# A change to a kernel

A Trainium2 kernel in raw Bass. Each change is traced through the code before it is run; then its result is given, and at the end why.

## The inputs

From the reference program:

~~~python
kernel_name = 'mk_decoder_postln_d2_seqx_r8_83b1b7'
~~~

The reference program's inputs, by name, type and shape:

~~~text
x: float32 [8, 128, 512]
ctx_4096: float32 [8, 128, 512]
L0_attn_Wq: float32 [512, 512]
L0_attn_bq: float32 [512]
L0_attn_Wk: float32 [512, 512]
L0_attn_bk: float32 [512]
L0_attn_Wv: float32 [512, 512]
L0_attn_bv: float32 [512]
L0_attn_Wo: float32 [512, 512]
L0_attn_bo: float32 [512]
L0_ffn_base_W: float32 [512, 512]
L0_ffn_gate_W: float32 [28, 512]
L0_ffn_lora_A: float32 [28, 8, 512]
L0_ffn_lora_B: float32 [28, 512, 8]
L1_attn_Wqkv: float32 [1536, 512]
L1_attn_q_ln_w: float32 [512]
L1_attn_q_ln_b: float32 [512]
L1_attn_k_ln_w: float32 [512]
L1_attn_k_ln_b: float32 [512]
L1_attn_Wout: float32 [512, 512]
L1_xattn_Wq: float32 [1536, 512]
L1_xattn_Wk: float32 [384, 512]
L1_xattn_Wv: float32 [384, 512]
L1_xattn_Wo: float32 [512, 1536]
L1_ffn_A: float32 [8, 16, 512]
L1_ffn_B: float32 [8, 512, 16]
L1_ffn_Wr: float32 [8, 512]
L1_ffn_br: float32 [8]
~~~

## The kernel

This version passes the check below. Parts that the changes do not touch are left out, as marked.

~~~python
from contextlib import ExitStack
import numpy as np
import concourse.bass as bass
from concourse import mybir
F32 = mybir.dt.float32
F32R = mybir.dt.float32r
ALU = mybir.AluOpType
ACT = mybir.ActivationFunctionType
AX = mybir.AxisListType.X
P = 128
B, L, D = 8, 128, 512
KT = D // P
SLOTS = 2
TRIPS = B // SLOTS
LAYERS = 6
H, HD = 32, 16
HT = P // HD
PAD = 2 * HD
CH = 4
NCH = H // CH
XH, XKV, XD = 16, 4, 96
XG = XH // XKV
WIDE, NARROW = 64, 32
XT = 2 * L
TOPK = int(2 * np.log(L))
NE, ER = 28, 8
GH = NE // 2
LH, LR = 8, 16
EPS = 1e-5
GONE = -3.0e38
PICKED = -1.0e38
TANK = 4608
PIECE = 512
def shape_constants():
# ... lines 35 to 41 left out
    inv1 = np.concatenate([weight * cos_e(t, ck), 2 * cos_e(t, sk)], 1).T / L
    inv2 = np.concatenate([-weight * sin_e(t, ck), 2 * sin_e(t, sk)], 1).T / L
    ctx_even = same.copy()
    ctx_even[L - 1, 0] += L
    odd = np.arange(1, 2 * L, 2)[: L // 2]
    ang = lambda n: 2 * np.pi * np.outer(n, odd) / (2 * L)
    lag_odd = np.concatenate([np.cos(ang(t)), np.sin(ang(t))], 1)
    full = np.arange(2 * L)
    co, so = np.cos(ang(full)), np.sin(ang(full))
    hold = lambda m: np.concatenate([m[: L - 1], m[L - 1:].sum(0, keepdims=True)], 0)
    ctx_odd = np.concatenate([hold(co), hold(so)], 1)
    ctx_odd_swap = np.concatenate([hold(so), hold(co)], 1)
    oute1 = np.concatenate([weight * cos_e(t, ck), 2 * cos_e(t, sk)], 1).T / (2 * L)
    oute2 = np.concatenate([weight * sin_e(t, ck), -2 * sin_e(t, sk)], 1).T / (2 * L)
    outo1 = np.concatenate([2 * np.cos(ang(t)), 2 * np.cos(ang(t))], 1).T / (2 * L)
    outo2 = np.concatenate([2 * np.sin(ang(t)), -2 * np.sin(ang(t))], 1).T / (2 * L)
    tables = [same, ctx_even, swap, ctx_odd, ctx_odd_swap, lag_odd, inv1, inv2, oute1, oute2, outo1, outo2]
    dft = np.stack(tables, 1).astype(np.float32)
    slopes = (1.0 / np.power(2.0, np.arange(1, H + 1, dtype=np.float32) * (8.0 / H))).astype(np.float64)
    rel = t[None, :] - t[:, None]
    causal = rel <= 0
    masks = np.stack([np.eye(P), np.where(causal, 0.0, -1e30), np.where(causal, rel, -1e36)], 1)
    even_odd = np.concatenate([np.arange(e, HT, 2) for e in range(HT // CH)])
    head_rows = (np.arange(P)[:, None] // HD == even_odd[None, :]).astype(np.float32)
    neg_scale = np.stack([np.full(H, -1.0 / np.sqrt(HD)), -slopes], 0)
    row_head = np.arange(KT)[None, :] * HT + np.arange(P)[:, None] // HD
    q_scale = (1.0 / np.sqrt(HD)) / slopes[row_head]
    small = np.concatenate([head_rows, np.broadcast_to(neg_scale.reshape(1, -1), (P, 2 * H)), q_scale], 1)
    return {
        "dft": dft, "masks": masks.astype(np.float32),
        "small": np.ascontiguousarray(small.astype(np.float32)),
    }, [float(s) for s in slopes]
def nth(trip, per_trip, j, before=0):
    return trip * per_trip + (j + before)
def decoder(nc, a, out, slopes):
    A0, AC, MOE, A1, XA, FF = range(LAYERS)
    TURNED = {A0: 0, MOE: 1, A1: 2, XA: 3, FF: 4}
    es = ExitStack()
    with es:
        def sb(name, shape, dt=F32):
            return es.enter_context(nc.sbuf_tensor(name, shape, dt))
        def sem(name):
            return es.enter_context(nc.semaphore(name))
        def per_slot(name):
            return [sem(f"{name}{s}") for s in range(SLOTS)]
        both = range(SLOTS)
        NG = NE + NE * ER
        NX, NKV = XH * XD, XKV * XD
        NXO = NX // P
        NL = LH * LR + LH
        WORDS = 32832
        wr = sb("wr", [P, WORDS], F32R)
        def region(at, k, n, parts=P):
            hi = wr[0:parts, at:at + k * n].rearrange("p (k n) -> p k n", k=k)
            lo = wr[0:parts, at + k * n:at + 2 * k * n].rearrange("p (k n) -> p k n", k=k)
            return hi, lo
        LOW, HIGH = 0, 16384
        AT_Q0, AT_O0 = LOW, LOW + 3 * 2 * KT * D
        AT_GL = HIGH
        AT_BASE = AT_GL + 2 * KT * NG
        AT_LB = AT_BASE + 2 * KT * D
        AT_QKV1 = LOW
        AT_O1 = AT_QKV1 + 2 * KT * 3 * D
        AT_XQ = HIGH
        AT_XK = AT_XQ + 2 * KT * NX
        AT_AL = AT_XK + 2 * KT * NKV
        AT_XV = LOW
        AT_XO = AT_XV + 2 * KT * NKV
        AT_BL = AT_XO + 2 * NXO * D
        w_qkv0 = [region(AT_Q0 + i * 2 * KT * D, KT, D) for i in range(3)]
        w_o0 = region(AT_O0, KT, D)
        w_gl, w_base = region(AT_GL, KT, NG), region(AT_BASE, KT, D)
        w_lb = region(AT_LB, 2, D, GH * ER)
# ... lines 115 to 131 left out
        xin = [sb(f"xin{s}", [P, D]) for s in both]
        xres = [sb(f"xres{s}", [P, D]) for s in both]
        cin = [sb(f"cin{s}", [P, D]) for s in both]
        tank = [sb(f"tank{s}", [P, TANK]) for s in both]
        st = [sb(f"stats{s}", [P, 160]) for s in both]
# ... lines 137 to 141 left out
        bank = [[es.enter_context(nc.psum_tensor(f"bank{s}_{i}", [P, 512], F32)) for i in range(4)] for s in both]
        between = [nc.dram_tensor(f"between{i}", (B, L, D), F32, kind="Internal").ap() for i in range(2)]
        def view(s, at, n, parts=P):
            return tank[s][0:parts, at:at + n]
# ... lines 146 to 152 left out
        def values_of(s, e):
            return vv[s].rearrange("p (h x) -> p h x", x=2 * PAD)[:, :, e * (PAD + HD):e * (PAD + HD) + HD]
        def every_other(ap, e):
            return ap.rearrange("p (h e d) -> p h e d", e=2, d=HD)[:, :, e, :]
# ... lines 157 to 179 left out
        dve_step = sem("dve_step")
# ... lines 181 to 189 left out
        ln_var = per_slot("ln_var")
        ln_rstd = per_slot("ln_rstd")
        x_ready = per_slot("x_ready")
        qk0_psum = sem("qk0_psum")
        qk0_ready = sem("qk0_ready")
# ... lines 195 to 237 left out
        xk_psum = sem("xk_psum")
        xk_ready = sem("xk_ready")
        xv_psum = per_slot("xv_psum")
        xv_ready = per_slot("xv_ready")
        xq_psum = per_slot("xq_psum")
        xq_ready = per_slot("xq_ready")
        xqT_psum = per_slot("xqT_psum")
        xqT_ready = per_slot("xqT_ready")
        xs_psum = per_slot("xs_psum")
        xmax_ready = per_slot("xmax_ready")
        xp_ready = per_slot("xp_ready")
        xpn_ready = per_slot("xpn_ready")
        xpT_psum = per_slot("xpT_psum")
        xpT_ready = per_slot("xpT_ready")
        xo_psum = per_slot("xo_psum")
        xo_hi = per_slot("xo_hi")
        xo_ready = per_slot("xo_ready")
        FREE = len(raw)
        PIECES_A0 = 2 * TRIPS
        PIECES_MOE = PIECES_A0 + 2
        PIECES_A1 = PIECES_MOE + 4 * TRIPS
        PIECES_XQ = PIECES_A1 + 4 * TRIPS
        PIECES_XV = PIECES_XQ + KT
        PIECES_XO = PIECES_XV + NXO
        PIECES_FF = PIECES_XO + KT + 1
        BN, MV, RSTD, SHIFT = slice(0, 6), slice(6, 8), slice(8, 9), slice(9, 10)
        QKBN, QKMV, QKRSTD = slice(12, 24), slice(24, 28), slice(28, 30)
        NEGMAX, ROWMAX, ROWSUM = slice(32, 64), slice(64, 96), slice(96, 128)
        LAGNEG, LAGSUM = slice(128, 132), slice(132, 136)
        TOP2 = slice(136, 144)
        ONE_A, ONE_B, ONE_C = slice(144, 145), slice(145, 146), slice(146, 147)
        EIGHT = slice(148, 156)
        def seq(trip, y, j=1):
            return nth(trip, 1, j, y * TRIPS)
        def turned(trip, y, ahead=0):
            return nth(trip, 1, 1 + ahead, TURNED[y] * TRIPS)
        def one_of(trip):
            return nth(trip, 1, 1)
        def heads_of(c):
            first = c * CH // HT * HT + c % (HT // CH)
            return range(first, first + HT - HT // CH + 1, HT // CH)
        def head_columns(at, c):
            h = heads_of(c)
            return slice(at.start + h.start, at.start + h.stop, h.step)
        def chunk(trip, l, j):
            return nth(trip, NCH, j, l * TRIPS * NCH)
        def attn(trip, l):
            return nth(trip, 1, 1, l * TRIPS)
        def mix(trip, y):
            return nth(trip, 1, 1, TRIPS if y == FF else 0)
        def f32(ap):
            return ap.bitcast(F32)
        def tiles(ap, k=KT):
            return ap.rearrange("p (k t) -> p k t", k=k)
        def tile_of(name, at, n, trip):
            count = -(-n // PIECE)
            w = n // count
            return [(a[name][:, bass.ds(trip, 1), j * w:(j + 1) * w].rearrange("p k n -> p (k n)"), w, P,
                     trip * n + (at + j * w), KT * n) for j in range(count)]
        def all_tiles(name, at, k, n, parts=P):
            return [(a[name][:, i, :], n, parts, at + i * n, k * n) for i in range(k)]
        def pieces_during_A0(trip):
            return tile_of("w_gl", AT_GL, NG, trip) + tile_of("w_base", AT_BASE, D, trip)
        def pieces_after_A0():
            return all_tiles("w_lb", AT_LB, 2, D, GH * ER)
        def pieces_during_AC(trip):
            return tile_of("w_qkv1", AT_QKV1, 3 * D, trip) + tile_of("w_o1", AT_O1, D, trip)
        def pieces_during_A1(trip):
            return tile_of("w_xq", AT_XQ, NX, trip) + tile_of("w_xk", AT_XK, NKV, trip)
        def pieces_from_A1():
            return (all_tiles("w_xv", AT_XV, KT, NKV) + all_tiles("w_xo", AT_XO, NXO, D)
                    + all_tiles("w_al", AT_AL, KT, NL) + all_tiles("w_bl", AT_BL, 1, D))
        block = es.enter_context(nc.Block())
        @block.sync
        def _(sp):
            def row(src, b):
                return src[bass.ds(b, 1)].rearrange("b p d -> (b p) d")
            def load_x(src, b, s):
                sp.dma_start(xin[s][:, :], row(src, b)).then_inc(x_loaded[s], 16)
            def load_residual(src, b, s):
                sp.dma_start(xres[s][:, :], row(src, b)).then_inc(r_loaded[s], 16)
            def fetch(pieces, trip, per_trip, before, which):
                for p, (src, n, parts, _, _) in list(enumerate(pieces))[which]:
                    sp.wait_ge(w_split, nth(trip, per_trip, FREE + p - 1, before))
                    hold()
                    sp.dma_start(raw[p % 2][0:parts, 0:n], src).then_inc(raw_loaded[p % 2], 16)
            def load_context(src, b, s):
                sp.dma_start(cin[s][:, :], row(src, b)).then_inc(c_loaded[s], 16)
            def hold():
                sp.nop(nofuse=True)
            def x_used(y, trip, s):
                if y == AC:
                    sp.wait_ge(xf_psum[s], one_of(trip))
                else:
                    sp.wait_ge(xT_psum[s], turned(trip, y))
                hold()
            def context_used(y, trip, s):
                if y == AC:
                    sp.wait_ge(ctxf_psum[s], nth(trip, 4, 4))
                else:
                    sp.wait_ge(xqT_psum[s], nth(trip, XKV, XKV))
                hold()
            def store(y, trip, s):
                sp.wait_ge(x_ready[s], seq(trip, y))
                dst = out if y == FF else between[y % 2]
                sp.dma_start(row(dst, trip * SLOTS + s), xres[s][:, :]).then_inc(stored[s], 16)
            for s in both:
                load_x(a["x"], s, s)
# ... lines 346 to 359 left out
            def trips_on(y, t, n):
                return (y + 1, t + n - TRIPS) if isinstance(t, int) and t + n >= TRIPS else (y, t + n)
            def source(y):
                return a["x"] if y == A0 else between[(y - 1) % 2]
            def fetch_during(y, t, which):
                if y in during:
                    pieces, per_trip, before = during[y]
                    fetch(pieces(t), t, per_trip, before, which)
            def load_x_after(y1, t1, y2, t2, s):
                if y2 < LAYERS:
                    x_used(y1, t1, s)
                    load_x(source(y2), t2 * SLOTS + s, s)
# ... lines 372 to 415 left out
            for s in both:
                sp.wait_ge(stored[s], 16 + 16 * LAYERS * TRIPS)
        @block.tensor
        def _(pe):
            mm = nc.tensor.matmul
            def mm3(dst, lhs, rhs, start, stop):
                mm(dst, lhs[1], rhs[0], start=start, stop=False)
                mm(dst, lhs[0], rhs[1], start=False, stop=False)
                return mm(dst, lhs[0], rhs[0], start=False, stop=stop)
            def pair(w, *at):
                return w[0][at], w[1][at]
            ALL = slice(None)
            def xT(s, k):
                return hTh[:, k, s, 1, :], hTl[:, k, s, 1, :]
            def x_to_features(trip, s, y, ahead, b):
                pe.wait_ge(x_loaded[s], nth(trip, 16, 16 + 16 * ahead, 16 * y * TRIPS))
                for m in range(KT):
                    ins = nc.tensor.transpose(bank[s][b][:, m * P:(m + 1) * P], xin[s][:, m * P:(m + 1) * P], ident)
                ins.then_inc(xT_psum[s], 1)
# ... lines 435 to 446 left out
            def v_first(trip, s):
                pe.wait_ge(w0_ready, 2 + 3)
                for k in range(KT):
                    ins = mm3(bank[s][2][:, :], xT(s, k), pair(w_qkv0[2], ALL, k), k == 0, k == KT - 1)
                ins.then_inc(v0_psum[s], 1)
            def project_second(trip, s, i, tiles_of=range(KT)):
                if i == 0:
                    pe.wait_ge(xT_ready[s], turned(trip, A1))
                for k in tiles_of:
                    ins = mm3(bank[s][i][:, :], xT(s, k), pair(w_qkv1, ALL, k, slice(i * D, (i + 1) * D)), k == 0, k == KT - 1)
                if KT - 1 in tiles_of:
                    ins.then_inc(proj_psum[s], 1)
            def normed_to_features(trip, s):
                pe.wait_ge(qkn_ready[s], one_of(trip))
                for i in (1, 0):
                    for m in range(KT):
                        ins = nc.tensor.transpose(bank[s][i][:, m * P:(m + 1) * P], pp[s][i][:, m * P:(m + 1) * P], ident)
                    ins.then_inc(qkT_psum[s], 1)
            def scores(trip, s, l, c):
                pe.wait_ge(kM_ready[s], chunk(trip, l, c + 1))
                if c == 0 and l == 1:
                    pe.wait_ge(qT_ready[s], one_of(trip))
                if c >= 2:
                    pe.wait_ge(max_ready[s], chunk(trip, l, c - 1))
                m = c * CH // HT
                mm(bank[s][c % 2][:, :], qT[s][:, m * P:(m + 1) * P], kM[s], start=True, stop=True
                   ).then_inc(scores_psum[s], 1)
# ... lines 474 to 482 left out
            def weigh_values(trip, s, l, c):
                pe.wait_ge(probsT_ready[s], chunk(trip, l, c + 1))
                m, e = c // 2, c % 2
                for j, h in enumerate(heads_of(c)):
                    ins = mm(bank[s][3][j * PAD:(j + 1) * PAD, m * P:(m + 1) * P], vv[s][:, h * PAD:(h + 1) * PAD],
                             pT[s][c % 2][:, j * P:(j + 1) * P], start=e == 0, stop=e == 1)
                ins.then_inc(pv_done[s], 1)
            def sums_to_features(trip, s, l):
                pe.wait_ge(sums_ready[s], nth(trip, 2, 2, 2 * l * TRIPS))
                for m in range(KT):
                    ins = nc.tensor.transpose(bank[s][0][:, m * P:(m + 1) * P], sums[s][:, m * P:(m + 1) * P], ident)
                ins.then_inc(sumsT_psum[s], 1)
            def attention_out(trip, s, l):
                pe.wait_ge(oT_ready[s], attn(trip, l))
                if l == 0:
                    pe.wait_ge(w0_ready, 2 + 4)
                w = (w_o0, w_o1)[l]
                for k in range(KT):
                    ins = mm3(bank[s][3][:, :], (hTh[:, k, s, 0, :], hTl[:, k, s, 0, :]), pair(w, ALL, k), k == 0, k == KT - 1)
                ins.then_inc(branch_psum[s], 1)
            def context_spectra(trip, s, part):
                for i in (2 * part, 2 * part + 1):
                    if part == 1:
                        pe.wait_ge(cross_ready[s], one_of(trip))
                    mm(bank[s][(2, 0, 1, 3)[i]][:, :], (DC, DCS, DO, DOS)[i], cin[s][:, :], start=True, stop=True
                       ).then_inc(ctxf_psum[s], 1)
            def x_spectrum(trip, s):
                pe.wait_ge(x_loaded[s], nth(trip, 16, 16, 16 * AC * TRIPS))
                pe.wait_ge(ln_var[s], seq(trip, AC, 0))
                mm(bank[s][3][:, :], DX, xin[s][:, :], start=True, stop=True).then_inc(xf_psum[s], 1)
            def correlation(trip, s):
                pe.wait_ge(cross_ready[s], one_of(trip))
                for m in range(KT):
                    mm(bank[s][2][:, m * P:(m + 1) * P], pr[s][0][:, m * P:(m + 1) * P], I1, start=True, stop=False)
                    ins = mm(bank[s][2][:, m * P:(m + 1) * P], pr[s][1][:, m * P:(m + 1) * P], I2, start=False, stop=True)
                ins.then_inc(corr_psum[s], 1)
            def lag_weights_to_lags(trip, s):
                pe.wait_ge(lagw_ready[s], one_of(trip))
                for m in range(KT):
                    ins = nc.tensor.transpose(bank[s][0][:, m * P:(m + 1) * P], pr[s][0][:, m * P:(m + 1) * P], ident)
                ins.then_inc(lagwT_psum[s], 1)
            def lag_spectrum(trip, s):
                pe.wait_ge(lagwT_ready[s], one_of(trip))
                pe.wait_ge(ctxf_ready[s], nth(trip, 4, 4))
                mm(bank[s][3][:, :], DX, pr[s][1], start=True, stop=True).then_inc(lagf_psum[s], 1)
                mm(bank[s][0][:, :], DL, pr[s][1], start=True, stop=True).then_inc(lagf_psum[s], 1)
            def shifted_sum(trip, s):
                for i, (t, src) in enumerate(((E1, lagv[s]), (E2, lage[s]), (O1, pr[s][0]), (O2, pr[s][1]))):
                    if i % 2 == 0:
                        pe.wait_ge(shift_ready[s], nth(trip, 2, i // 2 + 1))
                    ins = mm(bank[s][1][:, :], t, src, start=i == 0, stop=i == 3)
                ins.then_inc(branch_psum[s], 1)
            def gates_and_rank(trip, s):
                pe.wait_ge(xT_ready[s], turned(trip, MOE))
                for k in range(KT):
                    ins = mm3(bank[s][0][:, 0:NG], xT(s, k), pair(w_gl, ALL, k), k == 0, k == KT - 1)
                ins.then_inc(mix_psum[s], 1)
            def base(trip, s):
                pe.wait_ge(ln_var[s], seq(trip, MOE, 0))
                for k in range(KT):
                    mm3(bank[s][3][:, :], xT(s, k), pair(w_base, ALL, k), k == 0, False)
            def gated_to_rank(trip, s):
                pe.wait_ge(mixed_ready[s], mix(trip, MOE))
                n = GH * ER
                for i in range(2):
                    ins = nc.tensor.transpose(bank[s][2][0:n, i * P:(i + 1) * P], hg[s][:, i * n:(i + 1) * n], ident)
                ins.then_inc(mixedT_psum[s], 1)
            def experts_out(trip, s):
                pe.wait_ge(mixedT_ready[s], mix(trip, MOE))
                for i in range(2):
                    lhs = hTh[0:GH * ER, i, s, 0, :], hTl[0:GH * ER, i, s, 0, :]
                    ins = mm3(bank[s][3][:, :], lhs, pair(w_lb, ALL, i), False, i == 1)
                ins.then_inc(branch_psum[s], 1)
# ... lines 556 to 582 left out
            def cross_qT(trip, s, g):
                pe.wait_ge(xq_ready[s], nth(trip, XKV, g + 1))
                for j in range(XG):
                    ins = nc.tensor.transpose(bank[s][2][0:XD, j * P:(j + 1) * P], xq[s][:, j * XD:(j + 1) * XD], ident)
                ins.then_inc(xqT_psum[s], 1)
# ... lines 588 to 598 left out
            def cross_probsT(trip, s, g):
                for i in range(2):
                    pe.wait_ge(xpn_ready[s], nth(trip, 2 * XKV, 2 * g + i + 1))
                    for j in range(4):
                        at = (4 * i + j) * P
                        ins = nc.tensor.transpose(bank[s][i][:, j * P:(j + 1) * P], xp[s][:, at:at + P], ident)
                    ins.then_inc(xpT_psum[s], 1)
# ... lines 606 to 625 left out
            def routes_and_low(trip, s):
                pe.wait_ge(xT_ready[s], turned(trip, FF))
                for k in range(KT):
                    ins = mm3(bank[s][0][:, 0:NL], xT(s, k), pair(w_al, ALL, k), k == 0, k == KT - 1)
                ins.then_inc(mix_psum[s], 1)
            def low_to_rank(trip, s):
                pe.wait_ge(mixed_ready[s], mix(trip, FF))
                nc.tensor.transpose(bank[s][2][:, 0:P], low[s], ident).then_inc(mixedT_psum[s], 1)
            def heads_out(trip, s):
                pe.wait_ge(mixedT_ready[s], mix(trip, FF))
                mm3(bank[s][3][:, :], (hTh[:, 0, s, 0, :], hTl[:, 0, s, 0, :]), pair(w_bl, ALL, 0), True, True).then_inc(branch_psum[s], 1)
            def each(step, trip, *args):
                for s in both:
                    step(trip, s, *args)
            def self_attention(trip, l, next_x):
# ... lines 641 to 647 left out
                for s in both:
                    sums_to_features(trip, s, l)
                    weigh_values(trip, s, l, NCH - 1)
                if next_x is not None:
                    each(x_to_features, trip, next_x, 1, 1)
                each(attention_out, trip, l)
            def first_layer(trip, more):
                q_k_first(trip)
                v_first(trip, 0)
                each(scores, trip, 0, 0)
                v_first(trip, 1)
                self_attention(trip, 0, A0 if more else None)
            def last_layer(trip, more):
                each(routes_and_low, trip)
                if more:
                    each(x_to_features, trip, FF, 1, 1)
                each(low_to_rank, trip)
                each(heads_out, trip)
# ... lines 666 to 701 left out
                scores(trip, 1, 1, 0)
                self_attention(trip, 1, A1)
            pe.wait_ge(w_split, FREE + PIECES_XQ)
            with pe.Fori(0, TRIPS) as trip:
                each(cross_q, trip, 0)
                cross_keys(trip)
                pe.wait_ge(w_split, FREE + PIECES_XV)
                each(cross_kept_values, trip, 0)
                each(cross_qT, trip, 0)
                each(cross_kept_values, trip, 1)
                for g in range(XKV):
                    each(cross_scores, trip, g)
                    if g + 1 < XKV:
                        each(cross_q, trip, g + 1)
                    else:
                        each(x_to_features, trip, XA, 1, 2)
                    if g > 0:
                        each(cross_out, trip, g - 1)
                    each(cross_probsT, trip, g)
                    for s in both:
                        if g + 1 < XKV:
                            cross_qT(trip, s, g + 1)
                        cross_values(trip, s, g)
                each(cross_out, trip, XKV - 1)
            pe.wait_ge(w_split, FREE + PIECES_FF)
            with pe.Fori(0, TRIPS - 1) as trip:
                last_layer(trip, True)
            last_layer(TRIPS - 1, False)
        @block.scalar
        def _(act):
            av = nc.scalar.activation
            copy = nc.scalar.copy
            def xT_split(trip, s, y, ahead, b):
                act.wait_ge(xT_psum[s], turned(trip, y, ahead))
                copy(hTh[:, :, s, 1, :], tiles(bank[s][b][:, :])).then_inc(xT_hi[s], 1)
            def norm_x(y, trip, s):
                act.wait_ge(ln_rstd[s], nth(trip, 2, 2, 2 * y * TRIPS))
                av(xres[s][:, :], xres[s][:, :], ACT.Identity, bias=st[s][:, SHIFT], scale=st[s][:, RSTD]).then_inc(x_ready[s], 1)
            def close_layer(y, trip):
                for s in both:
                    norm_x(y, trip, s)
            def qT_second(trip, s):
                act.wait_ge(qkT_psum[s], nth(trip, 2, 2))
                for m in range(KT):
                    ins = av(qT[s][:, m * P:(m + 1) * P], bank[s][0][:, m * P:(m + 1) * P], ACT.Identity,
                             bias=cols[:, 3, m:m + 1], scale=cols[:, 2, m:m + 1])
                ins.then_inc(qT_ready[s], 1)
            def probs(trip, s, l, c):
                act.wait_ge(max_ready[s], chunk(trip, l, c + 1))
                for j, h in enumerate(heads_of(c)):
                    blockp = pp[s][c % 2][:, j * P:(j + 1) * P]
                    ins = av(blockp, blockp, ACT.Exp, bias=st[s][:, NEGMAX.start + h:NEGMAX.start + h + 1],
                             scale=(HD ** -0.5 if l == 0 else slopes[h]),
                             accum_out=st[s][:, ROWSUM.start + h:ROWSUM.start + h + 1])
                ins.then_inc(probs_ready[s], 1)
            def repeat_sums(trip, s, l):
                act.wait_ge(sums_ready[s], nth(trip, 2, 1, 2 * l * TRIPS))
                copy(sums[s].rearrange("p (h d) -> p h d", h=H), st[s][:, ROWSUM].unsqueeze(2).broadcast_to([P, H, HD])
                     ).then_inc(sums_ready[s], 1)
            def sumsT(trip, s, l):
                act.wait_ge(sumsT_psum[s], attn(trip, l))
                copy(sums[s], bank[s][0][:, :]).then_inc(sumsT_ready[s], 1)
            def oT_split(trip, s, l):
                act.wait_ge(heads_ready[s], attn(trip, l))
                copy(hTh[:, :, s, 0, :], tiles(hd[s])).then_inc(oT_hi[s], 1)
            def context_spectra(trip, s, part):
                for i in (2 * part, 2 * part + 1):
                    act.wait_ge(ctxf_psum[s], nth(trip, 4, i + 1))
                    copy(spec[s][i], bank[s][(2, 0, 1, 3)[i]][:, :]).then_inc(ctxf_ready[s], 1)
            def lag_exp(trip, s):
                act.wait_ge(lagmax_ready[s], one_of(trip))
                for m in range(KT):
                    ins = av(lage[s][:, m * P:(m + 1) * P], bank[s][2][:, m * P:(m + 1) * P], ACT.Exp,
                             bias=st[s][:, LAGNEG.start + m:LAGNEG.start + m + 1], scale=1.0)
                ins.then_inc(lagexp_ready[s], 1)
            def lag_weightsT(trip, s):
                act.wait_ge(lagwT_psum[s], one_of(trip))
                copy(pr[s][1], bank[s][0][:, :]).then_inc(lagwT_ready[s], 1)
            def gate_exp(trip, s):
                act.wait_ge(mixmax_ready[s], mix(trip, MOE))
                av(gates[s][:, 2, 0:NE], gates[s][:, 0, 0:NE], ACT.Exp, bias=st[s][:, ONE_A], scale=1.0
                   ).then_inc(mixexp_ready[s], 1)
            def gated_split(trip, s):
                act.wait_ge(mixedT_psum[s], mix(trip, MOE))
                copy(hTh[0:GH * ER, 0:2, s, 0, :], tiles(bank[s][2][0:GH * ER, 0:2 * P], 2)).then_inc(mixedT_hi[s], 1)
            def context_split(trip, s):
                act.wait_ge(c_loaded[s], nth(trip, 16, 16, 16 * TRIPS))
                act.wait_ge(branch_psum[s], seq(trip, XA, 0))
                copy(hTh[:, :, s, 0, :], tiles(cin[s][:, :])).then_inc(cT_hi[s], 1)
            def cross_keys(trip):
                for i in range(NKV // P):
                    act.wait_ge(xk_psum, nth(trip, NKV // P, i + 1))
                    for tile, row, g, first, n in places:
                        for s in both:
# ... lines 796 to 799 left out
            def cross_kept_values(trip, s, n):
                act.wait_ge(xv_psum[s], nth(trip, 2, n + 1))
                t = 1 - n
                copy(xv[s][:, t * NKV:(t + 1) * NKV], bank[s][3][:, 0:NKV]).then_inc(xv_ready[s], 1)
            def cross_q(trip, s, g):
                act.wait_ge(xq_psum[s], nth(trip, XKV, g + 1))
                if g == 0:
                    act.wait_ge(cT_ready[s], one_of(trip))
                copy(xq[s], bank[s][2][:, 0:XG * XD]).then_inc(xq_ready[s], 1)
            def cross_probs(trip, s, g):
                for i in range(2):
                    act.wait_ge(xmax_ready[s], nth(trip, 2 * XKV, 2 * g + i + 1))
                    for j in range(2):
                        h = 2 * i + j
# ... lines 814 to 817 left out
            def cross_heads(trip, s, g):
                act.wait_ge(xo_psum[s], nth(trip, XKV, g + 1))
                n = XG * XD // P
                copy(hTh[:, 0:n, s, 0, :], tiles(bank[s][0][:, 0:XG * XD], n)).then_inc(xo_hi[s], 1)
            def route_exp(trip, s):
                act.wait_ge(mixmax_ready[s], mix(trip, FF))
                av(st[s][:, EIGHT], st[s][:, EIGHT], ACT.Exp, bias=st[s][:, ONE_A], scale=1.0,
                   accum_out=st[s][:, ONE_B]).then_inc(mixexp_ready[s], 1)
            def low_split(trip, s):
                act.wait_ge(mixedT_psum[s], mix(trip, FF))
                copy(hTh[:, 0, s, 0, :], bank[s][2][:, 0:P]).then_inc(mixedT_hi[s], 1)
            def each(step, trip, *args):
                for s in both:
                    step(trip, s, *args)
# ... lines 832 to 840 left out
            def last_layer(trip, more):
                each(route_exp, trip)
                if more:
                    each(xT_split, trip, FF, 1, 1)
                each(low_split, trip)
                close_layer(FF, trip)
            each(xT_split, 0, A0, 0, 1)
            for i in range(4):
                act.wait_ge(ld_w0[min(i, 2)], 16 if i < 2 else 32)
                w = w_qkv0[i] if i < 3 else w_o0
                copy(w[0], tiles(tank[i // 2][:, i % 2 * KT * D:(i % 2 + 1) * KT * D])).then_inc(w0_hi, 1)
            with act.Fori(0, TRIPS - 1) as trip:
                first_layer(trip, True)
            first_layer(TRIPS - 1, False)
            with act.Fori(0, TRIPS) as trip:
                each(context_spectra, trip, 0)
                lag_exp(trip, 0)
# ... lines 858 to 862 left out
            each(xT_split, 0, MOE, 0, 3)
            with act.Fori(0, TRIPS) as trip:
                each(gate_exp, trip)
                each(xT_split, trip, MOE, 1, 1)
                each(gated_split, trip)
                close_layer(MOE, trip)
            with act.Fori(0, TRIPS) as trip:
                each(qT_second, trip)
                for c in range(NCH):
# ... lines 872 to 876 left out
                close_layer(A1, trip)
            with act.Fori(0, TRIPS) as trip:
                each(context_split, trip)
                each(cross_q, trip, 0)
# ... lines 881 to 883 left out
                for g in range(XKV):
                    each(cross_probs, trip, g)
                    if g + 1 < XKV:
                        each(cross_q, trip, g + 1)
                    else:
                        each(xT_split, trip, XA, 1, 2)
                    each(cross_heads, trip, g)
                close_layer(XA, trip)
            with act.Fori(0, TRIPS - 1) as trip:
                last_layer(trip, True)
            last_layer(TRIPS - 1, False)
        @block.gpsimd
        def _(pool):
            nc.gpsimd.memset(half[:, :], -0.5).then_inc(consts_ready, 1)
            for i in range(FREE):
                nc.gpsimd.memset(raw[i][:, 0:1], 0.0).then_inc(w_split, 1)
            for s in both:
                nc.gpsimd.memset(lag2[s][:, :, :], GONE).then_inc(consts_ready, 1)
                nc.gpsimd.memset(gate2[s][:, :], GONE).then_inc(consts_ready, 1)
                nc.gpsimd.memset(gates[s][:, :, :], GONE).then_inc(consts_ready, 1)
            pool.wait_ge(consts_ready, 1 + 3 * SLOTS)
            pool.wait_ge(ld_c, 64)
            def hold():
                pool.nop(nofuse=True)
            def add_bias(trip, s):
                pool.wait_ge(r_loaded[s], nth(trip, 16, 16))
                nc.gpsimd.tensor_tensor(xres[s][:, :], xres[s][:, :], bo_row, ALU.add).then_inc(x_biased, 1)
            def mask_keys(trip, s, l, c):
                if c > 0:
                    pool.wait_ge(scores_psum[s], chunk(trip, l, c))
                elif l == 0:
                    pool.wait_ge(qk0_ready, nth(trip, 2, 2))
                else:
                    pool.wait_ge(kT_ready[s], one_of(trip))
                m, j = c * CH // HT, c * CH % HT
                nc.gpsimd.tensor_tensor(kM[s].rearrange("p (h t) -> p h t", h=CH),
                                        kT[s][:, m * P:(m + 1) * P].unsqueeze(1).broadcast_to([P, CH, P]),
                                        head_rows[:, j:j + CH].unsqueeze(2).broadcast_to([P, CH, P]),
                                        ALU.mult).then_inc(kM_ready[s], 1)
            def rstd(y, trip, s):
                pool.wait_ge(ln_var[s], seq(trip, y))
                nc.gpsimd.tensor_tensor(st[s][:, RSTD], st[s][:, MV][:, 1:2], half[:, 0:1], ALU.pow
                                        ).then_inc(ln_rstd[s], 1)
                pool.wait_ge(ln_rstd[s], nth(trip, 2, 1, 2 * y * TRIPS))
                hold()
                nc.gpsimd.tensor_scalar(st[s][:, SHIFT], st[s][:, MV][:, 0:1], st[s][:, RSTD], -1.0, ALU.mult, ALU.mult
                                        ).then_inc(ln_rstd[s], 1)
            def rstd_qk(trip, s):
                pool.wait_ge(qk_var[s], one_of(trip))
                nc.gpsimd.tensor_tensor(st[s][:, QKRSTD], st[s][:, QKMV].rearrange("p (a b) -> p a b", b=2)[:, :, 1],
                                        half[:, 0:2], ALU.pow).then_inc(qk_rstd[s], 1)
            def split(pieces, p, trip, per_trip, before):
                _, n, parts, at, span = pieces[p]
                src = raw[p % 2][0:parts, 0:n]
                hi, lo = (wr[0:parts, bass.ds(x, n)] for x in (at, at + span))
                pool.wait_ge(raw_loaded[p % 2], nth(trip, 8 * per_trip, 16 * (p // 2 + 1), 8 * before))
                hold()
                nc.gpsimd.tensor_copy(hi, src).then_inc(w_hi, 1)
                pool.wait_ge(w_hi, nth(trip, per_trip, p + 1, before))
                nc.gpsimd.tensor_tensor(lo, src, f32(hi), ALU.subtract).then_inc(w_split, 1)
            def each(step, *args):
                for s in both:
                    step(*args, s) if step is rstd else step(args[0], s, *args[1:])
            def zeros_around_values():
                for s in both:
                    nc.gpsimd.memset(vv[s], 0.0).then_inc(consts_ready, 1)
            pool.wait_ge(w0_ready, 2 + 4)
            zeros_around_values()
            with pool.Fori(0, TRIPS) as trip:
                for p in range(2):
                    split(pieces_during_A0(trip), p, trip, 2, 0)
                for c in range(NCH):
                    each(mask_keys, trip, 0, c)
                    if c == 1:
                        each(add_bias, trip)
                each(rstd, A0, trip)
            for p in range(2):
                split(pieces_after_A0(), p, 0, 2, PIECES_A0)
            for s in both:
                pool.wait_ge(branch_psum[s], TRIPS * (A0 + 1))
            with pool.Fori(0, TRIPS) as trip:
                for p in range(4):
                    split(pieces_during_AC(trip), p, trip, 4, PIECES_MOE)
                each(rstd, AC, trip)
            with pool.Fori(0, TRIPS) as trip:
                each(rstd, MOE, trip)
            for s in both:
                pool.wait_ge(branch_psum[s], TRIPS * (MOE + 1))
            zeros_around_values()
            def second_attention(trip):
                for p in range(4):
# ... lines 975 to 977 left out
                    if p == 2:
                        rstd_qk(trip, 1)
                        for c in range(NCH):
                            each(mask_keys, trip, 1, c)
            with pool.Fori(0, TRIPS - 1) as trip:
                second_attention(trip)
                each(rstd, A1, trip)
            second_attention(TRIPS - 1)
            rest = pieces_from_A1()
            for s in both:
                pool.wait_ge(proj_psum[s], 3 * TRIPS)
            for p in range(KT - 1):
                split(rest, p, 0, len(rest), PIECES_XQ)
            each(rstd, A1, TRIPS - 1)
            for s in both:
                pool.wait_ge(branch_psum[s], TRIPS * (A1 + 1))
            for p in range(KT - 1, len(rest)):
                split(rest, p, 0, len(rest), PIECES_XQ)
            with pool.Fori(0, TRIPS) as trip:
                each(rstd, XA, trip)
            with pool.Fori(0, TRIPS) as trip:
                each(rstd, FF, trip)
        @block.vector
        def _(dve):
            DVE_STEPS = (22, 20, 20, 34, 38, 14)
            v = nc.vector
            taken = [0] * LAYERS
            def steps_done(y, trip, ins):
                taken[y] += 1
                ins.then_inc(dve_step, 1)
                dve.wait_ge(dve_step, nth(trip, DVE_STEPS[y], taken[y], TRIPS * sum(DVE_STEPS[:y])))
            def hold():
                dve.nop(nofuse=True)
            def xT_split(trip, s, y, ahead, b):
                dve.wait_ge(xT_hi[s], turned(trip, y, ahead))
                v.tensor_tensor(hTl[:, :, s, 1, :], tiles(bank[s][b][:, :]), f32(hTh[:, :, s, 1, :]), ALU.subtract
                                ).then_inc(xT_ready[s], 1)
            def v_first(trip, s):
                dve.wait_ge(v0_psum[s], one_of(trip))
                dve.wait_ge(consts_ready, 1 + 4 * SLOTS)
                for e in range(2):
                    ins = v.tensor_tensor(values_of(s, e), every_other(bank[s][2][:, :], e), every_other(bv_row, e), ALU.add)
                ins.then_inc(v_ready[s], 1)
# ... lines 1021 to 1040 left out
            def v_second(trip, s):
                dve.wait_ge(proj_psum[s], nth(trip, 3, 3))
                dve.wait_ge(consts_ready, 1 + 5 * SLOTS)
                for e in range(2):
                    ins = v.tensor_scalar(values_of(s, e), every_other(bank[s][2][:, :], e), -8.0, 8.0, ALU.max, ALU.min)
                ins.then_inc(v_ready[s], 1)
            def apply_norm(trip, s):
                dve.wait_ge(qk_rstd[s], one_of(trip))
                for i in range(2):
                    ins = v.tensor_scalar(pp[s][i], pp[s][i], st[s][:, QKMV.start + 2 * i:QKMV.start + 2 * i + 1],
                                          st[s][:, QKRSTD.start + i:QKRSTD.start + i + 1], ALU.subtract, ALU.mult)
                ins.then_inc(qkn_ready[s], 1)
            def kT_second(trip, s):
                dve.wait_ge(qkT_psum[s], nth(trip, 2, 1))
                for m in range(KT):
                    ins = v.tensor_scalar(kT[s][:, m * P:(m + 1) * P], bank[s][1][:, m * P:(m + 1) * P],
                                          cols[:, 4, m:m + 1], cols[:, 5, m:m + 1], ALU.mult, ALU.add)
                ins.then_inc(kT_ready[s], 1)
            def maxima(trip, s, l, c):
# ... lines 1060 to 1068 left out
                v.tensor_tensor(st[s][:, head_columns(NEGMAX, c)], st[s][:, head_columns(ROWMAX, c)],
                                neg_scale[l][:, head_columns(slice(0, H), c)], ALU.mult).then_inc(max_ready[s], 1)
            def probsT(trip, s, l, c):
                dve.wait_ge(probsT_psum[s], chunk(trip, l, c + 1))
                if c >= 2:
                    dve.wait_ge(pv_done[s], chunk(trip, l, c - 1))
                v.tensor_copy(pT[s][c % 2], bank[s][2][:, :]).then_inc(probsT_ready[s], 1)
            def reciprocal_sums(trip, s, l):
                dve.wait_ge(probs_ready[s], chunk(trip, l, NCH))
                v.reciprocal(st[s][:, ROWSUM], st[s][:, ROWSUM]).then_inc(sums_ready[s], 1)
            def heads(trip, s, l):
                dve.wait_ge(sumsT_ready[s], attn(trip, l))
                dve.wait_ge(pv_done[s], chunk(trip, l, NCH))
                v.tensor_tensor(hd[s], bank[s][3][:, :], sums[s], ALU.mult).then_inc(heads_ready[s], 1)
            def oT_split(trip, s, l):
                dve.wait_ge(oT_hi[s], attn(trip, l))
                v.tensor_tensor(hTl[:, :, s, 0, :], tiles(hd[s]), f32(hTh[:, :, s, 0, :]), ALU.subtract).then_inc(oT_ready[s], 1)
            def residual(y, trip, s, at):
                dve.wait_ge(branch_psum[s], seq(trip, y))
                if y == A0:
                    dve.wait_ge(x_biased, nth(trip, SLOTS, s + 1))
                else:
                    dve.wait_ge(r_loaded[s], nth(trip, 16, 16, 16 * y * TRIPS))
                steps_done(y, trip, v.tensor_tensor(xres[s][:, :], bank[s][at][:, :], xres[s][:, :], ALU.add))
                steps_done(y, trip, v.bn_stats(st[s][:, BN], xres[s][:, :]))
                hold()
                steps_done(y, trip, v.bn_aggr(st[s][:, MV], st[s][:, BN]))
                var = st[s][:, MV][:, 1:2]
                v.tensor_scalar(var, var, EPS, None, ALU.add).then_inc(ln_var[s], 1)
            def cross_products(trip, s):
                dve.wait_ge(xf_psum[s], one_of(trip))
                dve.wait_ge(ctxf_ready[s], nth(trip, 4, 2))
                v.tensor_tensor(pr[s][0], bank[s][3][:, :], spec[s][0], ALU.mult)
                v.tensor_tensor(pr[s][1], bank[s][3][:, :], spec[s][1], ALU.mult).then_inc(cross_ready[s], 1)
            def top_lags(trip, s):
                dve.wait_ge(corr_psum[s], one_of(trip))
# ... lines 1105 to 1136 left out
            def shift_products(trip, s):
                dve.wait_ge(ctxf_ready[s], nth(trip, 4, 4))
                dve.wait_ge(lagf_psum[s], nth(trip, 2, 2))
                for i, (d0, d1) in enumerate(((lagv[s], lage[s]), pr[s])):
                    src = bank[s][(3, 0)[i]][:, :]
                    v.tensor_tensor(d0, src, spec[s][2 * i], ALU.mult)
                    v.tensor_tensor(d1, src, spec[s][2 * i + 1], ALU.mult).then_inc(shift_ready[s], 1)
            def top_gates(trip, s):
                dve.wait_ge(mix_psum[s], mix(trip, MOE))
                logits = gates[s][:, 0, :]
                steps_done(MOE, trip, v.tensor_copy(logits[:, 0:NE], bank[s][0][:, 0:NE]))
                hold()
                steps_done(MOE, trip, v.max(st[s][:, TOP2], logits))
                v.tensor_scalar(st[s][:, ONE_A], st[s][:, TOP2][:, 0:1], -1.0, None, ALU.mult).then_inc(mixmax_ready[s], 1)
                steps_done(MOE, trip, v.tensor_copy(gate2[s][:, 0:2], st[s][:, TOP2][:, 0:2]))
                hold()
                steps_done(MOE, trip, v.match_replace(gates[s][:, 1, :], gate2[s][:, :], logits, GONE))
            def gated(trip, s):
                dve.wait_ge(mixexp_ready[s], mix(trip, MOE))
                e = gates[s][:, 2, 0:NE]
                steps_done(MOE, trip, v.scalar_tensor_tensor(out=e, in0=gates[s][:, 1, 0:NE], scalar=PICKED, in1=e,
                                                             op0=ALU.is_le, op1=ALU.mult, accum_out=st[s][:, ONE_B]))
                steps_done(MOE, trip, v.reciprocal(st[s][:, ONE_C], st[s][:, ONE_B]))
                steps_done(MOE, trip, v.tensor_scalar(e, e, st[s][:, ONE_C], 16.0 / ER, ALU.mult, ALU.mult))
                v.tensor_tensor(hg[s].rearrange("p (e r) -> p e r", e=NE), bank[s][0][:, NE:NG].rearrange("p (e r) -> p e r", e=NE),
                                e.unsqueeze(2).broadcast_to([P, NE, ER]), ALU.mult).then_inc(mixed_ready[s], 1)
            def gated_split(trip, s):
                dve.wait_ge(mixedT_hi[s], mix(trip, MOE))
                n = GH * ER
                v.tensor_tensor(hTl[0:n, 0:2, s, 0, :], tiles(bank[s][2][0:n, 0:2 * P], 2), f32(hTh[0:n, 0:2, s, 0, :]),
                                ALU.subtract).then_inc(mixedT_ready[s], 1)
            def context_split(trip, s):
                dve.wait_ge(cT_hi[s], one_of(trip))
                v.tensor_tensor(hTl[:, :, s, 0, :], tiles(cin[s][:, :]), f32(hTh[:, :, s, 0, :]), ALU.subtract
                                ).then_inc(cT_ready[s], 1)
            def cross_qT(trip, s, g):
                dve.wait_ge(xqT_psum[s], nth(trip, XKV, g + 1))
                v.tensor_copy(xqT[s], bank[s][2][0:XD, :]).then_inc(xqT_ready[s], 1)
            def cross_max(trip, s, g):
                for i in range(2):
                    dve.wait_ge(xs_psum[s], nth(trip, 2 * XKV, 2 * g + i + 1))
                    r = st[s][:, ROWMAX.start + 2 * i:ROWMAX.start + 2 * i + 2]
                    steps_done(XA, trip, v.tensor_reduce(r, bank[s][i][:, :].rearrange("p (h t) -> p h t", h=2), AX, ALU.max))
                    v.tensor_scalar(st[s][:, NEGMAX.start + 2 * i:NEGMAX.start + 2 * i + 2], r, -(XD ** -0.5), None, ALU.mult
                                    ).then_inc(xmax_ready[s], 1)
            def cross_probsT(trip, s, g):
                for i in range(2):
                    dve.wait_ge(xpT_psum[s], nth(trip, 2 * XKV, 2 * g + i + 1))
                    v.tensor_copy(xpT[s][:, i * 512:(i + 1) * 512], bank[s][i][:, :]).then_inc(xpT_ready[s], 1)
            def cross_norm(trip, s, g):
                for i in range(2):
# ... lines 1188 to 1190 left out
                    for j in range(2):
                        block = xp[s][:, (2 * i + j) * XT:(2 * i + j + 1) * XT]
                        ins = v.tensor_scalar(block, block, sums[:, j:j + 1], None, ALU.mult)
                    ins.then_inc(xpn_ready[s], 1)
            def cross_heads(trip, s, g):
                dve.wait_ge(xo_hi[s], nth(trip, XKV, g + 1))
                n = XG * XD // P
                v.tensor_tensor(hTl[:, 0:n, s, 0, :], tiles(bank[s][0][:, 0:XG * XD], n), f32(hTh[:, 0:n, s, 0, :]), ALU.subtract
                                ).then_inc(xo_ready[s], 1)
            def routes(trip, s):
                dve.wait_ge(mix_psum[s], mix(trip, FF))
                e = st[s][:, EIGHT]
                steps_done(FF, trip, v.tensor_tensor(e, bank[s][0][:, LH * LR:NL], br_row[:, :], ALU.add))
                steps_done(FF, trip, v.tensor_reduce(st[s][:, ONE_C], e, AX, ALU.max))
                v.tensor_scalar(st[s][:, ONE_A], st[s][:, ONE_C], -1.0, None, ALU.mult).then_inc(mixmax_ready[s], 1)
            def routed(trip, s):
                dve.wait_ge(mixexp_ready[s], mix(trip, FF))
                e = st[s][:, EIGHT]
                steps_done(FF, trip, v.reciprocal(st[s][:, ONE_C], st[s][:, ONE_B]))
                steps_done(FF, trip, v.tensor_scalar(e, e, st[s][:, ONE_C], LH * 32.0 / LR, ALU.mult, ALU.mult))
                v.tensor_tensor(low[s].rearrange("p (h r) -> p h r", h=LH), bank[s][0][:, 0:LH * LR].rearrange("p (h r) -> p h r", h=LH),
                                e.unsqueeze(2).broadcast_to([P, LH, LR]), ALU.mult).then_inc(mixed_ready[s], 1)
            def low_split(trip, s):
                dve.wait_ge(mixedT_hi[s], mix(trip, FF))
                v.tensor_tensor(hTl[:, 0, s, 0, :], bank[s][2][:, 0:P], f32(hTh[:, 0, s, 0, :]), ALU.subtract
                                ).then_inc(mixedT_ready[s], 1)
            def each(step, trip, *args):
                for s in both:
                    step(trip, s, *args)
            def self_attention(trip, l):
                for c in range(NCH):
                    each(maxima, trip, l, c)
                    if c == 0:
                        (v_first, v_second)[l](trip, 1)
                    else:
                        each(probsT, trip, l, c - 1)
                each(reciprocal_sums, trip, l)
                each(probsT, trip, l, NCH - 1)
                each(heads, trip, l)
                each(oT_split, trip, l)
            def close_layer(y, trip, at):
                for s in both:
                    residual(y, trip, s, at)
            dve.wait_ge(ld_masks, 16)
            dve.wait_ge(ld_c, 64)
            dve.wait_ge(consts_ready, 1 + 3 * SLOTS)
            for s in both:
                dve.wait_ge(stored[s], 16)
            for i in (2, 3):
                v.tensor_tensor(cols[:, i, :], cols[:, i, :], q_scale, ALU.mult).then_inc(w0_ready, 1)
            dve.wait_ge(w0_ready, 2)
            each(xT_split, 0, A0, 0, 1)
            for i in range(4):
                dve.wait_ge(w0_hi, i + 1)
                w = w_qkv0[i] if i < 3 else w_o0
                v.tensor_tensor(w[1], tiles(tank[i // 2][:, i % 2 * KT * D:(i % 2 + 1) * KT * D]), f32(w[0]), ALU.subtract
                                ).then_inc(w0_ready, 1)
            def first_layer(trip, more):
                qT_kT_first(trip)
                v_first(trip, 0)
                self_attention(trip, 0)
                if more:
                    each(xT_split, trip, A0, 1, 1)
                close_layer(A0, trip, 3)
            def last_layer(trip, more):
                each(routes, trip)
                each(routed, trip)
                if more:
                    each(xT_split, trip, FF, 1, 1)
                each(low_split, trip)
                close_layer(FF, trip, 3)
            dve.wait_ge(w0_ready, 2 + 4)
            with dve.Fori(0, TRIPS - 1) as trip:
                first_layer(trip, True)
            taken[A0] = 0
            first_layer(TRIPS - 1, False)
            with dve.Fori(0, TRIPS) as trip:
                each(cross_products, trip)
                for s in both:
                    top_lags(trip, s)
# ... lines 1271 to 1300 left out
            with dve.Fori(0, TRIPS - 1) as trip:
                last_layer(trip, True)
            taken[FF] = 0
            last_layer(TRIPS - 1, False)
            assert tuple(taken) == DVE_STEPS, taken
def features_first(w):
    n, k = w.shape
    return np.ascontiguousarray(w.T.reshape(k // P, P, n).transpose(1, 0, 2))
def kernel(**inputs):
# ... lines 1310 to 1340 left out
    aps = {k: nc.dram_tensor(f"{k}_dram", v.shape, F32, kind="ExternalInput").ap() for k, v in arrays.items()}
    out = nc.dram_tensor("out_dram", (B, L, D), F32, kind="ExternalOutput").ap()
# ... lines 1343 to 1346 left out
~~~

## The check

Each version is built for the chip and then run in the instruction-level simulator with its race detector on. The run must end, and the outputs must be finite and agree with the reference within bounds. A version can fail by a data race, a semaphore race, a deadlock, NaN or inf, wrong values, a read of memory that it has not written, or a refusal by the build. The simulator fills memory that was never written with NaN and refuses most reads of bytes that still belong to an earlier tile.

## Change 1, to the kernel above

~~~diff
--- before.py
+++ after.py
@@ -75,6 +75,7 @@
     return trip * per_trip + (j + before)
 def decoder(nc, a, out, slopes):
     A0, AC, MOE, A1, XA, FF = range(LAYERS)
+    NORMED_BY_ACT = (FF,)
     TURNED = {A0: 0, MOE: 1, A1: 2, XA: 3, FF: 4}
     es = ExitStack()
     with es:
@@ -271,6 +272,9 @@
             return nth(trip, 1, j, y * TRIPS)
         def turned(trip, y, ahead=0):
             return nth(trip, 1, 1 + ahead, TURNED[y] * TRIPS)
+        def normed(trip, y, j):
+            per_trip = [2 if z in NORMED_BY_ACT else 1 for z in range(LAYERS)]
+            return nth(trip, per_trip[y], j, TRIPS * sum(per_trip[:y]))
         def one_of(trip):
             return nth(trip, 1, 1)
         def heads_of(c):
@@ -735,11 +739,12 @@
                 act.wait_ge(xT_psum[s], turned(trip, y, ahead))
                 copy(hTh[:, :, s, 1, :], tiles(bank[s][b][:, :])).then_inc(xT_hi[s], 1)
             def norm_x(y, trip, s):
-                act.wait_ge(ln_rstd[s], nth(trip, 2, 2, 2 * y * TRIPS))
+                act.wait_ge(ln_rstd[s], normed(trip, y, 2))
                 av(xres[s][:, :], xres[s][:, :], ACT.Identity, bias=st[s][:, SHIFT], scale=st[s][:, RSTD]).then_inc(x_ready[s], 1)
             def close_layer(y, trip):
                 for s in both:
-                    norm_x(y, trip, s)
+                    if y in NORMED_BY_ACT:
+                        norm_x(y, trip, s)
             def qT_second(trip, s):
                 act.wait_ge(qkT_psum[s], nth(trip, 2, 2))
                 for m in range(KT):
@@ -924,10 +929,11 @@
                 pool.wait_ge(ln_var[s], seq(trip, y))
                 nc.gpsimd.tensor_tensor(st[s][:, RSTD], st[s][:, MV][:, 1:2], half[:, 0:1], ALU.pow
                                         ).then_inc(ln_rstd[s], 1)
-                pool.wait_ge(ln_rstd[s], nth(trip, 2, 1, 2 * y * TRIPS))
-                hold()
-                nc.gpsimd.tensor_scalar(st[s][:, SHIFT], st[s][:, MV][:, 0:1], st[s][:, RSTD], -1.0, ALU.mult, ALU.mult
-                                        ).then_inc(ln_rstd[s], 1)
+                if y in NORMED_BY_ACT:
+                    pool.wait_ge(ln_rstd[s], normed(trip, y, 1))
+                    hold()
+                    nc.gpsimd.tensor_scalar(st[s][:, SHIFT], st[s][:, MV][:, 0:1], st[s][:, RSTD], -1.0, ALU.mult, ALU.mult
+                                            ).then_inc(ln_rstd[s], 1)
             def rstd_qk(trip, s):
                 pool.wait_ge(qk_var[s], one_of(trip))
                 nc.gpsimd.tensor_tensor(st[s][:, QKRSTD], st[s][:, QKMV].rearrange("p (a b) -> p a b", b=2)[:, :, 1],
@@ -1228,9 +1234,16 @@
                 each(probsT, trip, l, NCH - 1)
                 each(heads, trip, l)
                 each(oT_split, trip, l)
+            def norm_x(y, trip, s):
+                dve.wait_ge(ln_rstd[s], normed(trip, y, 1))
+                v.tensor_scalar(xres[s][:, :], xres[s][:, :], st[s][:, MV][:, 0:1], st[s][:, RSTD], ALU.subtract, ALU.mult
+                                ).then_inc(x_ready[s], 1)
             def close_layer(y, trip, at):
                 for s in both:
                     residual(y, trip, s, at)
+                for s in both:
+                    if y not in NORMED_BY_ACT:
+                        norm_x(y, trip, s)
             dve.wait_ge(ld_masks, 16)
             dve.wait_ge(ld_c, 64)
             dve.wait_ge(consts_ready, 1 + 3 * SLOTS)
~~~

### Trace

1. The diff, in order.
 - `NORMED_BY_ACT = (FF,)` is a new tuple.
 - `normed(trip, y, j)` is a new target for `ln_rstd[s]`, with two counts per trip in FF and one elsewhere.
 - ACT `norm_x` waits on `normed(trip, y, 2)`, and ACT `close_layer` calls it only for FF.
 - Pool `rstd` makes its second wait, its nop and the SHIFT write only for FF.
 - A new DVE `norm_x` waits on `ln_rstd[s]`, reads `xres[s]`, MV[0] and RSTD, writes `xres[s]` and increments `x_ready[s]`. DVE `close_layer` runs both residuals, then both norms.

2. Counts on `ln_rstd[s]`, with TRIPS = 4.
 - Per-trip counts are [1,1,1,1,1,2]. A0 trip 0 waits for 1 and trip 3 for 4. MOE trip 1 waits for 1 + 1 + 8 = 10, and Pool has by then made 4 + 4 + 2 = 10 increments. XA trip 3 waits for 3 + 1 + 16 = 20.
 - FF has before = 20. In trip 0 Pool waits for 21 and ACT for 22. In trip 3 they wait for 6 + 21 = 27 and 6 + 22 = 28, and Pool's total is 20 + 8 = 28. The counts agree.

3. `x_ready[s]`: `store` waits on `seq(trip, y)`, which is 1 for A0 trip 0 and 24 for FF trip 3. DVE makes 20 increments and ACT 4. Could an ACT increment stand in for a DVE one? ACT's first waits for `ln_rstd` 22, which follows the FF residual. That residual waits for `r_loaded`, a load into `xres[s]` that must follow the store of XA trip 3, and the store waits for count 20. The SP lines placing that load are left out, but the passing code already needs the order because store and load share `xres[s]`. Distinct increments meet distinct waits.

4. Operands of the new instruction: `v.tensor_scalar(xres, xres, MV[:,0:1], RSTD, ALU.subtract, ALU.mult)`. One fp32 SBUF tensor and two fp32 [P,1] scalars have the form of `apply_norm`. The Trainium skill's VectorE page requires two pointer scalars of one dtype; both are F32. Input and output coincide exactly, so the half-split of a 2-port mode does not cross elements. The value is (x − mean)·rstd, the same as x·rstd − mean·rstd up to rounding.

5. Does DVE read its own unfinished writes? That page warns that the drain does not protect a same-engine read after write. The xres add, `bn_stats` and `bn_aggr` each end with `steps_done`, which waits for `dve_step`. The EPS add writes only MV[1] and increments `ln_var`; Pool waits for it, then writes RSTD and increments `ln_rstd`, for which DVE waits. MV[0], RSTD and xres are all complete. No step was added to `taken`, so the assertion on DVE_STEPS is unaffected.

6. Is a nop needed after the new wait? Pool's removed `hold()` followed a wait for a value that Pool itself had produced. `apply_norm` waits for `qk_rstd` and reads pointer scalars with no nop, and that form closes this.

7. Write after read on the next trip. DVE's `bn_aggr` of t+1 writes MV, and Pool's pow writes RSTD. Both follow residual t+1, which follows the load after store t, which follows `x_ready` from norm t. In A0 the residual instead waits for `x_biased`, and Pool's `add_bias` waits for `r_loaded`, so the chain is the same. Without the SHIFT write outside FF, who reads SHIFT? Only ACT's `norm_x` does, now only in FF, where Pool still writes it.

8. Can DVE and Pool wait in a ring? DVE issues `residual` for slots 0 and 1 before either norm, and Pool takes `ln_var[0]`, then `ln_var[1]`. Both are available.
 - AC: Pool does four splits before `rstd`. Their own waits are for `raw_loaded` and `w_hi`, and SP's fetches wait for `w_split`.
 - A1 trip 3: Pool waits for `proj_psum` 12, splits three pieces, then runs `rstd`. PE's projections of trip 3 come before the branch that DVE already consumed. The splits need SP fetches, and in SP's order these must come before the store of A1 trip 3, since that store already needed this `rstd`.
 - The full SP order is left out. A ring would need SP to wait on post-norm DVE work before those fetches. For XA's first `xqT_psum` this is impossible in the passing code, as PE first waits for PIECES_XV, which needs them.

9. What did ACT's removed waits also protect? ACT used to be held at every layer close until DVE's residual ended. It can now enter the next trip while DVE reads the branch bank.
 - A0 to AC: ACT copies banks 2 and 0 to `spec` after `ctxf_psum`; the residual reads bank 3. PE waited for `oT_ready` in `attention_out`, so DVE's reads of the old tank contents, `hd` included, are over.
 - AC t to t+1: the residual reads bank 1. ACT overwrites `spec[0]` and `spec[1]` after `ctxf_psum`. DVE's reads of them in `shift_products` precede `shift_ready`, for which PE's `shifted_sum` waits. With PE issuing the next spectra afterwards, this closes; that loop is left out. Bank 1 is next touched in part 1, behind `cross_ready` of t+1, which DVE issues after its residual.
 - AC to MOE: ACT reads bank 3 in `xT_split` with b = 3 while DVE may read bank 1. These are different banks, so the collision rule of the Trainium skill's PSUM page is not met.

10. The remaining boundaries.
 - MOE: `gate_exp` waits for `mixmax_ready`, from DVE after the prior residual; the ahead `xT_split` waits for PE's transpose and writes only hTh index 1.
 - A1: `qT_second` needs `qkT_psum`, behind DVE's `qkn_ready`; `probs` needs `max_ready`.
 - XA: `context_split` writes hTh index 0 after `branch_psum`, so PE's reads are finished, and DVE's reads too, through `oT_ready` at A1 to XA and through `xo_ready` between XA trips. `cross_q` at g = 0 waits for `cT_ready`, which DVE increments only after its previous close. Hence `xq`, the keys and bank 3 in `cross_kept_values` come later on ACT.
 - FF: `route_exp` waits for `mixmax_ready`.

11. Could PE have relied on ACT's delay before rewriting a residual bank? `x_spectrum` and `base` wait directly for `ln_var`; `weigh_values` waits for DVE's `probsT_ready`; `heads_out` waits for `mixedT_ready`. The XA bank 3 writers' waits are left out and cannot be checked. Whether left-out lines call `norm_x` or `residual` directly, bypassing `close_layer`, also cannot be seen; the printed closes all go through it.

12. Weighing. No printed line yields a fault. The riskiest new access is DVE's in-place write of `xres[s]` with RSTD, closed by `dve.wait_ge(ln_rstd[s], normed(trip, y, 1))` together with the `steps_done` waits. The riskiest lost order is ACT's early `spec` write, closed by `shift_ready` through PE. Left-out SP and PE order leaves some doubt. The forecast is a pass.

Verdict before the run: it passes the check (chance of passing: 87 in 100).

### Result

The version passed the check.

## Why change 1 passed

A near version failed with a data race:

~~~text
RaceCondition: Single-core race (core 0)
WRITE(stats1) without proper synchronization with prior op READ(stats1) which is Pool instruction #139, but this WRITE is only synchronized with Pool instructions through #138.
Prior Instruction I-4073 :  PL TensorScalarPtr out=[dt.float32@stats1_set+9:[[160, 128], [1, 1]]] in=[dt.float32@stats1_set+6:[[160, 128], [1, 1]], dt.float32@stats1_set+8:[[160, 128], [1, 1]], -1] op0=AluOpType.mult reverse0=False op1=AluOpType.mult reverse1=False apply_transpose=False is_tensor_scalar_addr=False is_scalar_tensor_tensor=False is_tensor_tensor_scan=False negate_second_output=False  update:S[ln_rstd1]++1
[cut]
~~~

From that version to this one:

~~~diff
--- before.py
+++ after.py
@@ -273,4 +273,7 @@
         def turned(trip, y, ahead=0):
             return nth(trip, 1, 1 + ahead, TURNED[y] * TRIPS)
+        def normed(trip, y, j):
+            per_trip = [2 if z in NORMED_BY_ACT else 1 for z in range(LAYERS)]
+            return nth(trip, per_trip[y], j, TRIPS * sum(per_trip[:y]))
         def one_of(trip):
             return nth(trip, 1, 1)
@@ -737,5 +740,5 @@
                 copy(hTh[:, :, s, 1, :], tiles(bank[s][b][:, :])).then_inc(xT_hi[s], 1)
             def norm_x(y, trip, s):
-                act.wait_ge(ln_rstd[s], nth(trip, 2, 2, 2 * y * TRIPS))
+                act.wait_ge(ln_rstd[s], normed(trip, y, 2))
                 av(xres[s][:, :], xres[s][:, :], ACT.Identity, bias=st[s][:, SHIFT], scale=st[s][:, RSTD]).then_inc(x_ready[s], 1)
             def close_layer(y, trip):
@@ -927,8 +930,9 @@
                 nc.gpsimd.tensor_tensor(st[s][:, RSTD], st[s][:, MV][:, 1:2], half[:, 0:1], ALU.pow
                                         ).then_inc(ln_rstd[s], 1)
-                pool.wait_ge(ln_rstd[s], nth(trip, 2, 1, 2 * y * TRIPS))
-                hold()
-                nc.gpsimd.tensor_scalar(st[s][:, SHIFT], st[s][:, MV][:, 0:1], st[s][:, RSTD], -1.0, ALU.mult, ALU.mult
-                                        ).then_inc(ln_rstd[s], 1)
+                if y in NORMED_BY_ACT:
+                    pool.wait_ge(ln_rstd[s], normed(trip, y, 1))
+                    hold()
+                    nc.gpsimd.tensor_scalar(st[s][:, SHIFT], st[s][:, MV][:, 0:1], st[s][:, RSTD], -1.0, ALU.mult, ALU.mult
+                                            ).then_inc(ln_rstd[s], 1)
             def rstd_qk(trip, s):
                 pool.wait_ge(qk_var[s], one_of(trip))
@@ -1232,5 +1236,5 @@
                 each(oT_split, trip, l)
             def norm_x(y, trip, s):
-                dve.wait_ge(ln_rstd[s], nth(trip, 2, 1, 2 * y * TRIPS))
+                dve.wait_ge(ln_rstd[s], normed(trip, y, 1))
                 v.tensor_scalar(xres[s][:, :], xres[s][:, :], st[s][:, MV][:, 0:1], st[s][:, RSTD], ALU.subtract, ALU.mult
                                 ).then_inc(x_ready[s], 1)
~~~

The easiest place to break is Pool's last read of MV before DVE's next `bn_aggr` rewrites it. In the passing kernel, ACT waited for both `ln_rstd` increments. The chain `x_ready`, store, load, `r_loaded`, DVE `residual` then carried that order on, through `x_biased` in A0.

In the near version DVE normalised after `nth(trip, 2, 1, 2 * y * TRIPS)`, which in A0 trip 0 is 1. Pool still went on to the SHIFT `tensor_scalar`, whose increment makes 2. In AC neither `norm_x` nor the store chain waited for that second increment; DVE's next wait on `ln_rstd[s]` comes only after its next `bn_aggr`. The message names it as Pool #139, reading `stats1` at +6 and +8 and updating `ln_rstd1`, with the write ordered only through #138, likely the pow. The writer is cut from the message; it is likely DVE's `bn_aggr` into MV, which overlaps +6.

In this version `if y in NORMED_BY_ACT:` removes that instruction outside FF. The pow is then Pool's last reader of MV, and `dve.wait_ge(ln_rstd[s], normed(trip, y, 1))` waits for it. In FF the SHIFT read stays, and ACT waits for it with `normed(trip, y, 2)`. `normed` keeps the targets equal to the real counts: 20 before FF and 28 at the end.

The deciding rule comes from the message: a write must be synchronised with the prior read on the other engine. Behaviour on a chip was not run.

The trace in hindsight. The forecast was right. Steps 2, 5 and 7 decide it: the counts agree, DVE waits for Pool's pow, and the next write of MV follows the norm. 

Step 7 asks who reads SHIFT. It does not note that the instruction computing SHIFT also reads MV, so dropping it outside FF is what makes DVE's wait for the first increment cover Pool's last read. That reason is only implied.

Steps 3, 8 and 9 lean on left-out SP or PE order, and step 11 says the XA bank 3 writers cannot be seen. Step 6 rests on the existing form of `apply_norm`. The pass settles these doubts for the simulator only.

To carry over. When a consumer moves to another engine and waits for an earlier increment, list every later instruction of the producer that still reads the shared bytes, and check that the next writer is ordered after the last of them.
